# Deeper software pipelining of the mixer stage: layer-norm statistics one group further ahead, later output normalisation, and an earlier start for the key projections of the next stage

A Trainium2 kernel in raw Bass, reviewed for correctness before it was run.

## The reference

~~~python
import numpy as np
import jax
import jax.numpy as jnp
def _softmax(x, axis=-1):
    return jax.nn.softmax(x, axis=axis)
def _gelu(x):
    return jax.nn.gelu(x, approximate=True)
def _silu(x):
    return jax.nn.silu(x)
def _sigmoid(x):
    return jax.nn.sigmoid(x)
def _layernorm(x, axis=-1, eps=1e-05):
    m = jnp.mean(x, axis=axis, keepdims=True)
    v = jnp.var(x, axis=axis, keepdims=True)
    return (x - m) / jnp.sqrt(v + eps)
def _scatter_add(tgt, idx, src, axis=0):
    return tgt.at[idx].add(src)
def _segment_sum(src, seg, n):
    return jax.ops.segment_sum(src, seg, n)
kernel_name = 'mk_decoder_postln_d1_seqx_r4_eae3f8'
def setup_inputs(seed: int=0):
    np.random.seed(seed)
    _w = jnp.asarray
    def _rec_inputs():
        import jax
        import jax.numpy as jnp
        _rk = jax.random.key(seed)
        x = 7.22e-05 + 1 * jax.random.normal(jax.random.fold_in(_rk, 1), (64, 128, 256), jnp.float32)
        _lenS = 128 - jax.random.randint(jax.random.fold_in(_rk, 7), (64,), 0, max(1, 128 // 4) + 1, jnp.int32)
        _lenS2 = 128 - jax.random.randint(jax.random.fold_in(_rk, 8), (64,), 0, max(1, 128 // 4) + 1, jnp.int32)
        _ctx_768P = jax.random.normal(jax.random.fold_in(_rk, 11), (64, 16, 192), jnp.float32)
        _ctx_768c = jax.random.dirichlet(jax.random.fold_in(_rk, 511), 0.3 * jnp.ones((16,), jnp.float32), (64, 128))
        _ctx_768t = jnp.einsum('bsk,bkd->bsd', _ctx_768c, _ctx_768P)
        _ctx_768t = _ctx_768t * jax.lax.rsqrt(jnp.mean(jnp.square(_ctx_768t)) + 1e-12) * 0.953939
        ctx_768 = 2.09791e-05 + 1.00001 * (_ctx_768t + 0.3 * jax.random.normal(jax.random.fold_in(_rk, 611), (64, 128, 192), jnp.float32))
        return (x, ctx_768)
    x, ctx_768 = _rec_inputs()
    def _L0_attn_setup():
        import jax, jax.numpy as jnp
        import numpy as np
        LN_EPS = 1e-05
        def _layernorm(x, gamma, beta):
            mu = jnp.mean(x, axis=-1, keepdims=True)
            var = jnp.var(x, axis=-1, keepdims=True)
            return (x - mu) * jax.lax.rsqrt(var + LN_EPS) * gamma + beta
        key = jax.random.key(seed)
        ks = jax.random.split(key, 6)
        B, T, C = (4, 1024, 256)
        xavier = float(np.sqrt(6.0 / (C + C)))
        inp = {'x': jax.random.normal(ks[0], (B, T, C), dtype=jnp.float32), 'time_decay': jnp.zeros((C,), dtype=jnp.float32), 'time_first': jnp.ones((C,), dtype=jnp.float32), 'Wk': jax.random.uniform(ks[1], (C, C), jnp.float32, -xavier, xavier), 'Wv': jax.random.uniform(ks[2], (C, C), jnp.float32, -xavier, xavier), 'Wr': jax.random.uniform(ks[3], (C, C), jnp.float32, -xavier, xavier), 'Wo': jax.random.uniform(ks[4], (C, C), jnp.float32, -xavier, xavier), 'ln_gamma': jnp.ones((C,), dtype=jnp.float32), 'ln_beta': jnp.zeros((C,), dtype=jnp.float32)}
        return inp
    _L0_attn_all = _L0_attn_setup()
    _L0_attn_in = {k: v for k, v in _L0_attn_all.items() if k in ('time_decay', 'time_first', 'Wk', 'Wv', 'Wr', 'Wo', 'ln_gamma', 'ln_beta')}
    del _L0_attn_all
    def _L0_xattn_setup():
        import jax, jax.numpy as jnp
        import numpy as np
        HEADS = 8
        DIM_HEAD = 64
        SCALE = DIM_HEAD ** (-0.5)
        key = jax.random.key(seed)
        ks = jax.random.split(key, 7)
        b, n, m = (4, 512, 256)
        qd, cd, inner = (256, 192, HEADS * DIM_HEAD)
        s = lambda fan_in: 1.0 / np.sqrt(fan_in)
        return {'x': jax.random.normal(ks[0], (b, n, qd), jnp.float32), 'context': jax.random.normal(ks[1], (b, m, cd), jnp.float32), 'Wq': jax.random.normal(ks[2], (qd, inner), jnp.float32) * s(qd), 'Wk': jax.random.normal(ks[3], (cd, inner), jnp.float32) * s(cd), 'Wv': jax.random.normal(ks[4], (cd, inner), jnp.float32) * s(cd), 'Wout': jax.random.normal(ks[5], (inner, qd), jnp.float32) * s(inner), 'bout': jax.random.normal(ks[6], (qd,), jnp.float32) * 0.01}
    _L0_xattn_all = _L0_xattn_setup()
    _L0_xattn_in = {k: v for k, v in _L0_xattn_all.items() if k in ('Wq', 'Wk', 'Wv', 'Wout', 'bout')}
    del _L0_xattn_all
    def _L0_ffn_setup():
        import jax, jax.numpy as jnp
        import numpy as np
        B, S, D = (2, 512, 256)
        E, G, K = (32, 8, 4)
        H, SH = (512, 512)
        CAP_FACTOR = 1.25
        def _l2norm(v):
            n = jnp.linalg.norm(v, axis=-1, keepdims=True)
            return v / jnp.maximum(n, 1e-12)
        key = jax.random.key(seed)
        ks = jax.random.split(key, 10)
        x = jax.random.normal(ks[0], (B, S, D), jnp.float32)
        group_centroids = jax.random.normal(ks[1], (G, D), jnp.float32) * 0.02
        expert_centroids = jax.random.normal(ks[2], (E, D), jnp.float32) * 0.02
        bias = jnp.zeros((E,), jnp.float32)
        sd_in = 1.0 / np.sqrt(D).astype(np.float32)
        sd_h = 1.0 / np.sqrt(H).astype(np.float32)
        wg = jax.random.normal(ks[3], (E, D, H), jnp.float32) * sd_in
        wu = jax.random.normal(ks[4], (E, D, H), jnp.float32) * sd_in
        wd = jax.random.normal(ks[5], (E, H, D), jnp.float32) * sd_h
        sg = jax.random.normal(ks[6], (D, SH), jnp.float32) * sd_in
        su = jax.random.normal(ks[7], (D, SH), jnp.float32) * sd_in
        sd_w = jax.random.normal(ks[8], (SH, D), jnp.float32) * sd_h
        return dict(x=x, group_centroids=group_centroids, expert_centroids=expert_centroids, bias=bias, wg=wg, wu=wu, wd=wd, sg=sg, su=su, sd=sd_w)
    _L0_ffn_all = _L0_ffn_setup()
    _L0_ffn_in = {k: v for k, v in _L0_ffn_all.items() if k in ('group_centroids', 'expert_centroids', 'bias', 'wg', 'wu', 'wd', 'sg', 'su', 'sd')}
    del _L0_ffn_all
    return {'x': x, 'ctx_768': ctx_768, 'L0_attn_time_decay': _L0_attn_in['time_decay'], 'L0_attn_time_first': _L0_attn_in['time_first'], 'L0_attn_Wk': _L0_attn_in['Wk'], 'L0_attn_Wv': _L0_attn_in['Wv'], 'L0_attn_Wr': _L0_attn_in['Wr'], 'L0_attn_Wo': _L0_attn_in['Wo'], 'L0_attn_ln_gamma': _L0_attn_in['ln_gamma'], 'L0_attn_ln_beta': _L0_attn_in['ln_beta'], 'L0_xattn_Wq': _L0_xattn_in['Wq'], 'L0_xattn_Wk': _L0_xattn_in['Wk'], 'L0_xattn_Wv': _L0_xattn_in['Wv'], 'L0_xattn_Wout': _L0_xattn_in['Wout'], 'L0_xattn_bout': _L0_xattn_in['bout'], 'L0_ffn_group_centroids': _L0_ffn_in['group_centroids'], 'L0_ffn_expert_centroids': _L0_ffn_in['expert_centroids'], 'L0_ffn_bias': _L0_ffn_in['bias'], 'L0_ffn_wg': _L0_ffn_in['wg'], 'L0_ffn_wu': _L0_ffn_in['wu'], 'L0_ffn_wd': _L0_ffn_in['wd'], 'L0_ffn_sg': _L0_ffn_in['sg'], 'L0_ffn_su': _L0_ffn_in['su'], 'L0_ffn_sd': _L0_ffn_in['sd']}
def reference(x, ctx_768, L0_attn_time_decay, L0_attn_time_first, L0_attn_Wk, L0_attn_Wv, L0_attn_Wr, L0_attn_Wo, L0_attn_ln_gamma, L0_attn_ln_beta, L0_xattn_Wq, L0_xattn_Wk, L0_xattn_Wv, L0_xattn_Wout, L0_xattn_bout, L0_ffn_group_centroids, L0_ffn_expert_centroids, L0_ffn_bias, L0_ffn_wg, L0_ffn_wu, L0_ffn_wd, L0_ffn_sg, L0_ffn_su, L0_ffn_sd):
    import jax
    import jax.numpy as jnp
    def _L0_attn_ref(x, time_decay, time_first, Wk, Wv, Wr, Wo, ln_gamma, ln_beta):
        import jax, jax.numpy as jnp
        import numpy as np
        LN_EPS = 1e-05
        def _layernorm(x, gamma, beta):
            mu = jnp.mean(x, axis=-1, keepdims=True)
            var = jnp.var(x, axis=-1, keepdims=True)
            return (x - mu) * jax.lax.rsqrt(var + LN_EPS) * gamma + beta
        B, T, C = x.shape
        xn = _layernorm(x, ln_gamma, ln_beta)
        k = jnp.einsum('btc,dc->btd', xn, Wk)
        v = jnp.einsum('btc,dc->btd', xn, Wv)
        r = jnp.einsum('btc,dc->btd', xn, Wr)
        td = jax.nn.sigmoid(time_decay)
        tf = jax.nn.sigmoid(time_first)
        kv = k * v
        t_idx = jnp.arange(T, dtype=x.dtype)[None, :, None]
        weighted_kv = kv * jnp.power(td[None, None, :], t_idx)
        csum = jnp.cumsum(weighted_kv, axis=1)
        shifted = jnp.concatenate([jnp.zeros((B, 1, C), dtype=x.dtype), csum[:, :-1]], axis=1)
        wkv = tf * kv + td * shifted
        out = jnp.einsum('btc,dc->btd', jax.nn.sigmoid(r) * wkv, Wo)
        return out
    def _L0_xattn_ref(x, context, Wq, Wk, Wv, Wout, bout):
        import jax, jax.numpy as jnp
        import numpy as np
        HEADS = 8
        DIM_HEAD = 64
        SCALE = DIM_HEAD ** (-0.5)
        b, n, _ = x.shape
        m = context.shape[1]
        q = (x @ Wq).reshape(b, n, HEADS, DIM_HEAD)
        k = (context @ Wk).reshape(b, m, HEADS, DIM_HEAD)
        v = (context @ Wv).reshape(b, m, HEADS, DIM_HEAD)
        sim = jnp.einsum('bihd,bjhd->bhij', q, k) * SCALE
        attn = jax.nn.softmax(sim, axis=-1)
        out = jnp.einsum('bhij,bjhd->bihd', attn, v).reshape(b, n, HEADS * DIM_HEAD)
        return out @ Wout + bout
    def _L0_ffn_ref(x, group_centroids, expert_centroids, bias, wg, wu, wd, sg, su, sd):
        import jax, jax.numpy as jnp
        import numpy as np
        B, S, D = (2, 512, 256)
        E, G, K = (32, 8, 4)
        H, SH = (512, 512)
        CAP_FACTOR = 1.25
        def _l2norm(v):
            n = jnp.linalg.norm(v, axis=-1, keepdims=True)
            return v / jnp.maximum(n, 1e-12)
        b, s, d = x.shape
        xf = x.reshape(-1, d)
        N = xf.shape[0]
        shared = jax.nn.silu(xf @ sg) * (xf @ su) @ sd
        xn = _l2norm(xf)
        group_scores = xn @ _l2norm(group_centroids).T
        n_top_groups = max(1, G // 2)
        _, top_group_idx = jax.lax.top_k(group_scores, n_top_groups)
        expert_scores = xn @ _l2norm(expert_centroids).T + bias
        expert_to_group = jnp.arange(E) // (E // G)
        sel = jnp.zeros((N, G), xf.dtype).at[jnp.arange(N)[:, None], top_group_idx].set(1.0)
        group_mask = sel[:, expert_to_group]
        masked = expert_scores * group_mask + (1.0 - group_mask) * -1000000000.0
        top_scores, top_idx = jax.lax.top_k(masked, K)
        gates = jax.nn.softmax(top_scores, axis=-1)
        capacity = max(1, int(N / E * K * CAP_FACTOR))
        flat_e = top_idx.reshape(-1)
        flat_g = gates.reshape(-1)
        tok = jnp.repeat(jnp.arange(N), K)
        onehot = jax.nn.one_hot(flat_e, E, dtype=jnp.int32)
        pos = jnp.cumsum(onehot, axis=0)[jnp.arange(N * K), flat_e] - 1
        keep = pos < capacity
        e_s = jnp.where(keep, flat_e, E)
        p_s = jnp.where(keep, pos, 0)
        buf = jnp.zeros((E + 1, capacity, d), xf.dtype).at[e_s, p_s].set(xf[tok])[:E]
        h = jax.nn.silu(jnp.einsum('ecd,edh->ech', buf, wg)) * jnp.einsum('ecd,edh->ech', buf, wu)
        out_e = jnp.einsum('ech,ehd->ecd', h, wd)
        gathered = out_e[flat_e, jnp.minimum(pos, capacity - 1)]
        contrib = gathered * (flat_g * keep.astype(xf.dtype))[:, None]
        routed = jnp.zeros_like(xf).at[tok].add(contrib)
        return (shared + routed).reshape(b, s, d)
    x = _layernorm(x + _L0_attn_ref(x, L0_attn_time_decay, L0_attn_time_first, L0_attn_Wk, L0_attn_Wv, L0_attn_Wr, L0_attn_Wo, L0_attn_ln_gamma, L0_attn_ln_beta), axis=-1)
    x = _layernorm(x + _L0_xattn_ref(x, ctx_768, L0_xattn_Wq, L0_xattn_Wk, L0_xattn_Wv, L0_xattn_Wout, L0_xattn_bout), axis=-1)
    x = _layernorm(x + _L0_ffn_ref(x, L0_ffn_group_centroids, L0_ffn_expert_centroids, L0_ffn_bias, L0_ffn_wg, L0_ffn_wu, L0_ffn_wd, L0_ffn_sg, L0_ffn_su, L0_ffn_sd), axis=-1)
    return x
_drawn_inputs = setup_inputs
def setup_inputs(seed=0):
    import zlib
    import numpy as np
    out = dict(_drawn_inputs(seed))
    spreads = {'L0_attn_time_decay': (0.0, 0.1),
     'L0_attn_time_first': (1.0, 0.2),
     'L0_attn_ln_gamma': (1.0, 0.2),
     'L0_attn_ln_beta': (0.0, 0.1),
     'L0_ffn_bias': (0.0, 0.1)}
    factors = {}
    for name, (base, spread) in spreads.items():
        noise = np.random.default_rng([zlib.crc32(name.encode()), seed]).standard_normal(out[name].shape)
        drawn = base * np.exp(spread * noise) if base else spread * noise
        out[name] = jnp.asarray(drawn.astype(out[name].dtype))
    for name, factor in factors.items():
        out[name] = (out[name] * factor).astype(out[name].dtype)
    return out
~~~

## The kernel before

This version passed the check below.

Parts that the change does not touch are left out, as marked.

~~~python
from contextlib import ExitStack
import concourse.bass as bass
from concourse import mybir
F32 = mybir.dt.float32
F32R = mybir.dt.float32r
I32 = mybir.dt.int32
U32 = mybir.dt.uint32
ALU = mybir.AluOpType
ACT = mybir.ActivationFunctionType
AX = mybir.AxisListType
P = 128
B, T, D = 64, 128, 256
TG = 4
NG = B // TG
GW = TG * T
GX = TG * D
DC = D // P
CD, CC = 192, 96
HEADS, DH = 8, 64
INNER = HEADS * DH
IC = INNER // P
HID = 512
HC = HID // P
E, G, K = 32, 8, 4
EG = E // G
NTOP = G // 2
CAP = int(B * T / E * K * 1.25)
TI, RT = 2, 128
SETW = TI * RT
NSET = -(-CAP // SETW)
ES = NSET * SETW
PARTS = -(-(E * NSET + 3) // P)
SLOTS = E * ES
FAR = 4 * SLOTS
SG = 3
RING = 4
EPS = 1e-5
SCALE = DH ** -0.5
NEG = 1e9
def rows(x, g, j=0, n=TG):
    return x[:, bass.ds(g * GX + j * D, n * D)]
def grouped(ap, n=TG):
    return ap.rearrange("p (t d) -> p t d", t=n)
def apart(eng, past):
    eng.sem_inc(past, 1)
ONE = 1
DMA = 16
def begin(eng, *counts, dma=()):
    for c in counts:
        eng.sem_inc(c, ONE)
    for c in dma:
        eng.sem_inc(c, DMA)
class Parts:
    def __init__(self, nc, ctx, tag):
        self.nc, self.ctx, self.tag = nc, ctx, tag
    def sb(self, name, shape, dt=F32):
        return self.ctx.enter_context(self.nc.sbuf_tensor(self.tag + name, shape, dt))
    def bank(self, name):
        return self.ctx.enter_context(self.nc.psum_tensor(self.tag + name, [P, 512], F32))
    def sem(self, name):
        return self.ctx.enter_context(self.nc.semaphore(self.tag + name))
# ... lines 62 to 70 left out
def mixer_stage(nc, k, dram):
    with ExitStack() as ctx:
# ... lines 73 to 79 left out
        FILLS, TABLES = 10, 4 + 3 * DC
# ... lines 81 to 94 left out
        ahead = {"q": k.wg, "k": k.wu_both, "v": k.wd_both}
        ah_rdy, al_rdy, a_done, a_act, cl_rdy = (p.sem(n) for n in ("ah", "al", "a_done", "a_act", "cl"))
        MOMENTS = TG + 1
        AH = {"k": 2, "c": 4, "q": 5, "v": 7}
        AL = {"zero": 2, "k": 4, "c": 5, "q": 6, "v": 8}
        AHEAD_BANKS = [("k", 0, bank_t[0]), ("k", 1, bank_t[1]), ("k", 2, bank_k), ("k", 3, bank_r),
                       ("v", 0, bank_v[0]), ("v", 1, bank_v[1]), ("v", 2, bank_t[0]), ("v", 3, bank_t[1])]
        high_rdy, low_rdy, off_done, xl_rdy = (p.sem(n) for n in ("high", "low", "off_done", "xl"))
        LOWS = 3 * DC + 3
        mv_rdy, rs_rdy = p.sem("mv"), p.sem("rs")
        xn_rdy, t_done, xnt_rdy = p.sem("xn"), p.sem("t_done"), p.sem("xnt")
        kvr_done, kv_rdy, sr_rdy = p.sem("kvr"), p.sem("kv"), p.sem("sr")
        w_rdy, run_rdy, wkv_rdy, y_rdy = p.sem("w"), p.sem("run"), p.sem("wkv"), p.sem("y")
        o_done, h_rdy, mv2_rdy = p.sem("o_done"), p.sem("h"), p.sem("mv2")
        x1_rdy, kc_rdy = p.sem("x1"), p.sem("kc")
        OUT = 4
        def at_least(g, n):
            return not isinstance(g, int) or g >= n
        def more(g, n=1):
            return not isinstance(g, int) or g + n < NG
        def periods(eng, period):
            period(0, 0)
            period(1, 1)
            with eng.Fori(1, NG // 2 - 1) as i:
                period(2 * i, 0)
                period(2 * i + 1, 1)
            period(NG - 2, 0)
            period(NG - 1, 1)
        with nc.Block() as block:
            @block.sync
            def _(sp):
                begin(sp, dma=(x_in, w_in,))
                sp.dma_start(grouped(rows(k.x, 0)), dram["x"].rearrange("b t d -> t b d")[:, 0:TG, :]).then_inc(x_in, 16)
                for n in "kvr":
                    sp.dma_start(w[n][:], dram["w" + n].rearrange("(c p) n -> p c n", p=P)).then_inc(w_in, 16)
                with nc.allow_non_contiguous_dma(reason="short vectors"):
                    for dst, src in ((k.gam, dram["gam"]), (k.bet, dram["bet"]), (td, dram["td"]), (tf, dram["tf"])):
                        sp.dma_start(dst[:], src.rearrange("(c p) -> p c", p=P)).then_inc(vec_in, 16)
                sp.dma_start(w["o"][:], dram["wo"].rearrange("(c p) n -> p c n", p=P)).then_inc(w_in, 16)
                sp.dma_start(cen[0:G], dram["gcen"]).then_inc(cen_in, 16)
                sp.dma_start(cen[G:G + E], dram["ecen"]).then_inc(cen_in, 16)
                sp.dma_start(k.ebias[:], dram["ebias"].rearrange("(a e) -> a e", a=1).to_broadcast([P, E])).then_inc(cen_in, 16)
                sp.dma_start(k.bout[:], dram["bout"].rearrange("(a e) -> a e", a=1).to_broadcast([P, D])).then_inc(cen_in, 16)
                with sp.Fori(1, NG) as g:
                    sp.wait_ge(x_in, DMA + 16 * g)
                    sp.dma_start(grouped(rows(k.x, g)),
# ... lines 141 to 150 left out
            def _(pe):
                begin(pe, t_done, kvr_done, o_done)
                def turn(g):
# ... lines 154 to 156 left out
                    for c in range(DC):
# ... lines 158 to 161 left out
                        last.then_inc(t_done, 1)
                def project_ahead(jobs):
                    for job in jobs:
                        kind, m, bank = AHEAD_BANKS[job]
# ... lines 166 to 177 left out
                        if kind == "k":
                            five = [(weight, token) for weight, token in
                                    with_context(ahead[kind], k.ct, slice(m * P, (m + 1) * P), slice(0, GW))]
                        else:
                            five = [(token, weight) for weight, token in
                                    with_context(ahead[kind], k.ct, slice(0, INNER), slice(m * T, (m + 1) * T))]
# ... lines 184 to 200 left out
                def mix(g, par, h):
# ... lines 202 to 209 left out
                    last.then_inc(o_done, 1)
                def period(g, par):
                    project(g, par, 0)
                    if isinstance(g, int) and g == 0:
# ... lines 214 to 217 left out
                        last.then_inc(cen_t, 1)
                    if more(g):
                        turn(g + 1)
                    project(g, par, 1)
# ... lines 222 to 225 left out
                    for i, n in enumerate("kvr"):
                        if n not in names:
                            continue
                        for c in range(DC):
                            for q in range(DC):
                                last = pe.matmul(bank_o[0][:, i * DC + c:i * DC + c + 1], w[n][:, q, c * P:(c + 1) * P],
                                                 k.bet[:, q:q + 1], start=(q == 0), stop=(q == DC - 1))
                    last.then_inc(off_done, 1)
                pe.wait_ge(w_in, DMA + 64)
                pe.wait_ge(vec_in, 64)
                offsets("kv")
                turn(0)
                offsets("r")
                pe.wait_ge(low_rdy, ONE + 3 * DC)
                periods(pe, period)
                project_ahead(range(2))
                mix(NG - 1, 1, 0)
                mix(NG - 1, 1, 1)
                project_ahead(range(2, 8))
            @block.scalar
            def _(act):
                begin(act, xn_rdy, xnt_rdy, sr_rdy, kc_rdy, x1_rdy, high_rdy)
                def high_ahead(n):
                    if n == "c":
                        act.wait_ge(k.c_in, 48)
                        for c in range(2):
                            act.activation(k.ct[:, 2 * c, :], k.ctx_raw[:, c, :], ACT.Copy).then_inc(ah_rdy, 1)
                    elif n == "q":
                        act.activation(k.wg[0][:], k.turned[n][:, 0:DC, :], ACT.Copy).then_inc(ah_rdy, 1)
                    else:
                        act.wait_ge(k.wp_in, 8 * 16)
                        for c in range(2):
                            act.activation(ahead[n][:, 2 * c, :], k.turned[n][:, c, :], ACT.Copy).then_inc(ah_rdy, 1)
                def empty_ahead(jobs):
                    for job in jobs:
                        kind, m, bank = AHEAD_BANKS[job]
                        act.wait_ge(a_done, job + 1)
                        act.activation(k.turned[kind][:, m, :], bank[:], ACT.Copy).then_inc(a_act, 1)
                def norm_in(g):
                    act.wait_ge(rs_rdy, ONE + 4 * (g + 1))
                    act.wait_ge(t_done, ONE + DC * g)
                    for j in range(TG):
# ... lines 268 to 276 left out
                def keys(g, c):
# ... lines 278 to 280 left out
                    act.activation(kc[:, c, :], bank_k[:], ACT.Identity, bias=offset["k"][:, c:c + 1]).then_inc(kc_rdy, 1)
                def gate(g, c):
                    act.wait_ge(kvr_done, ONE + 3 * DC * g + 3 * c + 3)
                    if at_least(g, 1):
                        act.wait_ge(y_rdy, ONE + DC * (g - 1) + c + 1)
                    act.activation(sr[:, c, :], bank_r[:], ACT.Sigmoid, bias=offset["r"][:, c:c + 1]).then_inc(sr_rdy, 1)
                def norm_out(g):
                    act.wait_ge(rs_rdy, ONE + 4 * (g + OUT + 1))
                    for j in range(TG):
                        last = act.activation(rows(k.x, g, j, 1), rows(k.x, g, j, 1), ACT.Identity,
                                              bias=off[:, TG + j:TG + j + 1], scale=rs[:, TG + j:TG + j + 1])
                    last.then_inc(x1_rdy, 1)
                def period(g, par):
                    keys(g, 0)
                    if not more(g):
                        high_ahead("k")
                        high_ahead("c")
                    gate(g, 0)
                    if more(g):
                        turned(g + 1, 1 - par)
                    else:
                        high_ahead("q")
                        high_ahead("v")
                    keys(g, 1)
                    gate(g, 1)
                    if more(g, 2):
                        norm_in(g + 2)
                    if at_least(g, 2):
                        norm_out(g - 2)
                def weights_high():
                    act.wait_ge(w_in, DMA + 64)
                    for n in "kvr":
                        for c in range(DC):
                            act.activation(parts[n][0][:, c, :], w[n][:, c, :], ACT.Identity, scale=k.gam[:, c:c + 1])\
                               .then_inc(high_rdy, 1)
                act.wait_ge(vec_in, 64)
                act.activation(k.td[:], td[:], ACT.Sigmoid).then_inc(sig, 1)
                act.activation(k.tf[:], tf[:], ACT.Sigmoid).then_inc(sig, 1)
                weights_high()
                norm_in(0)
                turned(0, 0)
                norm_in(1)
                act.wait_ge(low_rdy, ONE + LOWS)
                periods(act, period)
                empty_ahead(range(2))
                norm_out(NG - 2)
                empty_ahead((2, 3, 6, 7))
                norm_out(NG - 1)
            @block.gpsimd
            def _(pool):
                begin(pool, rs_rdy, w_rdy, y_rdy)
                def root(n, first, last):
                    if last > TG:
                        pool.wait_ge(mv2_rdy, ONE + MOMENTS * (n - OUT + 1))
                        if at_least(n, OUT + 1):
                            pool.wait_ge(x1_rdy, ONE + n - OUT)
                    if first < TG:
                        pool.wait_ge(mv_rdy, ONE + MOMENTS * (n + 1))
                        if at_least(n, 1):
                            pool.wait_ge(xn_rdy, ONE + n)
                    cols = slice(first, last)
                    apart(pool, k.past_pool)
                    pool.tensor_scalar(ve[:, cols], mv[:, cols, 1], EPS, None, ALU.add).then_inc(rs_rdy, 1)
                    pool.tensor_scalar(nm[:, cols], mv[:, cols, 0], -1.0, None, ALU.mult).then_inc(rs_rdy, 1)
                    pool.wait_ge(rs_rdy, ONE + 4 * n + 2)
                    pool.tensor_tensor(rs[:, cols], ve[:, cols], k.mhalf[:, cols], ALU.pow).then_inc(rs_rdy, 1)
                    pool.wait_ge(rs_rdy, ONE + 4 * n + 3)
                    pool.tensor_tensor(off[:, cols], nm[:, cols], rs[:, cols], ALU.mult).then_inc(rs_rdy, 1)
                def context_low():
                    pool.wait_ge(ah_rdy, AH["c"] - 1)
                    pool.tensor_tensor(k.ct[:, 1, :], k.ctx_raw[:, 0, :], k.ct[:, 0, :].bitcast(F32), ALU.subtract)\
                        .then_inc(cl_rdy, 1)
                def decayed(g, c):
                    pool.wait_ge(kv_rdy, ONE + DC * g + c + 1)
                    if at_least(g, 1):
                        pool.wait_ge(run_rdy, ONE + DC * (g - 1) + c + 1)
                    pool.tensor_tensor(k.wkv_in[:, c, 1:GW + 1].rearrange("p (b t) -> p b t", b=TG),
                                       kv[:, c, :].rearrange("p (b t) -> p b t", b=TG),
                                       k.decay[:, c, None, :].to_broadcast([P, TG, T]), ALU.mult).then_inc(w_rdy, 1)
                def gated(g, par, c):
                    pool.wait_ge(wkv_rdy, ONE + DC * g + c + 1)
                    pool.wait_ge(sr_rdy, ONE + DC * g + c + 1)
                    if at_least(g, 2):
                        pool.wait_ge(o_done, ONE + 2 * (g - 1))
                    pool.tensor_tensor(y[par][:, c, :], run[:, c, :], sr[:, c, :], ALU.mult).then_inc(y_rdy, 1)
                def period(g, par):
                    decayed(g, 0)
                    root(g + 2, 0 if more(g, 2) else TG, 2 * TG if at_least(g, 2) else TG)
                    if not more(g):
                        context_low()
                    decayed(g, 1)
                    gated(g, par, 0)
                    gated(g, par, 1)
                pool.memset(k.ident[:], 0.0).then_inc(fill, 1)
                pool.memset(k.before[:], 1.0).then_inc(fill, 1)
                pool.memset(k.ones[:], 1.0).then_inc(fill, 1)
                pool.memset(k.mhalf[:], -0.5).then_inc(fill, 1)
                pool.memset(half[:], 0.5).then_inc(fill, 1)
                pool.memset(k.keep[:], 1.0).then_inc(fill, 1)
                pool.wait_ge(fill, 6)
                pool.affine_select(out=k.ident[:], in_=k.ident[:], compare_op=ALU.not_equal, fill=1.0, base=0,
                                   pattern=[[-1, P]], channel_multiplier=1).then_inc(fill, 1)
                pool.affine_select(out=k.before[:], in_=k.before[:], compare_op=ALU.is_gt, fill=0.0, base=0,
                                   pattern=[[1, P]], channel_multiplier=-1).then_inc(fill, 1)
                pool.memset(k.keep[:].rearrange("p (b t) -> p b t", b=TG)[:, :, 0:1], 0.0).then_inc(fill, 1)
                pool.iota(k.iota_e[:], pattern=[[1, E]], base=0, channel_multiplier=0,
                          allow_small_or_imprecise_dtypes=True).then_inc(fill, 1)
                pool.wait_ge(fill, FILLS)
                root(0, 0, TG)
                pool.wait_ge(cent, 1)
                pool.tensor_tensor(nrm[:, 1:2], nrm[:, 0:1], half[0:G + E, :], ALU.pow).then_inc(fill, 1)
                root(1, 0, TG)
                pool.wait_ge(table, TABLES)
                periods(pool, period)
                root(NG - 2 + OUT, TG, 2 * TG)
                root(NG - 1 + OUT, TG, 2 * TG)
            @block.vector
            def _(dve):
                begin(dve, mv_rdy, kv_rdy, run_rdy, wkv_rdy, h_rdy, mv2_rdy, low_rdy, xl_rdy)
                def moments(g, first, roots, st, mv_s):
                    if at_least(g, 1):
                        dve.wait_ge(rs_rdy, ONE + 4 * roots)
                    apart(dve, k.past_dve)
                    for j in range(TG):
                        dve.bn_stats(st[:, j, :], rows(k.x, g, j, 1)).then_inc(mv_s, 1)
                    for j in range(TG):
                        dve.wait_ge(mv_s, ONE + MOMENTS * g + j + 1)
                        apart(dve, k.past_dve)
                        last = dve.bn_aggr(mv[:, first + j, :], st[:, j, :])
                    last.then_inc(mv_s, 1)
                def moments_in(g):
                    dve.wait_ge(x_in, DMA + 16 * (g + 1))
                    moments(g, 0, g, stat, mv_rdy)
                def moments_out(g):
                    dve.wait_ge(h_rdy, ONE + 2 * (g + 1))
                    moments(g, TG, g + OUT, stat2, mv2_rdy)
                def low_ahead(n):
                    if n == "c":
                        dve.wait_ge(ah_rdy, AH["c"])
                        dve.tensor_tensor(k.ct[DH:P, 2, :], k.ctx_raw[DH:P, 1, :], k.ct[DH:P, 2, :].bitcast(F32),
                                          ALU.subtract).then_inc(al_rdy, 1)
                    elif n == "q":
                        dve.wait_ge(ah_rdy, AH["q"])
                        dve.tensor_tensor(k.wg[1][:], k.turned["q"][:, 0:DC, :], k.wg[0][:].bitcast(F32), ALU.subtract)\
                           .then_inc(al_rdy, 1)
                    else:
                        dve.wait_ge(ah_rdy, AH[n])
                        for c, side in ((0, slice(0, P)), (1, slice(0, DH))):
                            dve.tensor_tensor(ahead[n][side, 2 * c + 1, :], k.turned[n][side, c, :],
                                              ahead[n][side, 2 * c, :].bitcast(F32), ALU.subtract).then_inc(al_rdy, 1)
                def empty_ahead(jobs):
                    for job in jobs:
                        kind, m, bank = AHEAD_BANKS[job]
# ... lines 434 to 462 left out
                    dve.tensor_tensor_scan(run[:, c, :], k.keep[:], k.wkv_in[:, c, 0:GW], 0.0,
                                           ALU.mult, ALU.add).then_inc(run_rdy, 1)
                    dve.wait_ge(run_rdy, ONE + DC * g + c + 1)
                    dve.scalar_tensor_tensor(run[:, c, :], kv[:, c, :], k.tf[:, c:c + 1], run[:, c, :],
                                             ALU.mult, ALU.add).then_inc(wkv_rdy, 1)
                def residual(g, h):
                    dve.wait_ge(o_done, ONE + 2 * g + h + 1)
                    dve.tensor_tensor(rows(k.x, g, 2 * h, 2), bank_o[h][:], rows(k.x, g, 2 * h, 2), ALU.add)\
                       .then_inc(h_rdy, 1)
                def period(g, par):
                    if at_least(g, 2):
                        residual(g - 2, 0)
                        residual(g - 2, 1)
                        moments_out(g - 2)
                    keyed(g, 0)
                    if more(g, 2):
                        moments_in(g + 2)
                    if not more(g):
                        low_ahead("k")
                        low_ahead("c")
                    summed(g, 0)
                    if isinstance(g, int) and g == 0:
                        centroids_kept()
                    keyed(g, 1)
                    if more(g):
                        turned_low(g + 1, 1 - par)
                    else:
                        low_ahead("q")
                    summed(g, 1)
                def decays():
                    dve.wait_ge(sig, 2)
                    dve.wait_ge(fill, FILLS)
# ... lines 495 to 516 left out
                    dve.tensor_copy(k.cent[:], bank_o[1][:, 0:DC * (G + E)].rearrange("p (c e) -> p c e", c=DC))\
                       .then_inc(cent, 1)
                dve.memset(zero[:], 0.0).then_inc(table, 1)
                dve.memset(k.count[:], 0.0).then_inc(table, 1)
                dve.memset(k.wkv_in[:], 0.0).then_inc(table, 1)
                for n in "kv":
                    dve.memset(ahead[n][DH:P, 3, :].bitcast(F32), 0.0).then_inc(al_rdy, 1)
                moments_in(0)
                weights_low()
                moments_in(1)
                centroid_squares()
                turned_low(0, 0)
                offsets_kept()
                decays()
                centroids_normed()
                dve.wait_ge(low_rdy, ONE + LOWS)
                periods(dve, period)
                residual(NG - 2, 0)
                residual(NG - 2, 1)
                low_ahead("v")
                moments_out(NG - 2)
                residual(NG - 1, 0)
                residual(NG - 1, 1)
                moments_out(NG - 1)
                empty_ahead((4, 5))
class Plan:
    def __init__(self, k, p):
        self.k, self.done = k, 0
        self.taken, self.n_items, self.more = (p.sb(n, [P, E]) for n in ("taken", "n_items", "more"))
        self.ones, self.upto, self.whole = (p.sb(n, [P, E]) for n in ("p_ones", "upto", "whole"))
        self.item, self.col = p.sb("item", [P, PARTS]), p.sb("col", [P, PARTS, 4])
# ... lines 548 to 561 left out
    def count_items(self, dve, bank):
        taken, n_items, more, ones, upto = self.taken, self.n_items, self.more, self.ones, self.upto
        then = self.stepper(dve)
        dve.wait_ge(self.total, 1)
        then(dve.tensor_scalar(taken[:], bank[:, 0:E], float(CAP), None, ALU.min))
        then(dve.tensor_scalar(n_items[:], taken[:], 0.0, None, ALU.is_gt))
        for s in range(1, NSET):
            then(dve.tensor_scalar(more[:], taken[:], float(s * SETW), None, ALU.is_gt))
            then(dve.tensor_tensor(n_items[:], n_items[:], more[:], ALU.add))
        then(dve.memset(ones[:], 1.0))
        then(dve.tensor_tensor_scan(upto[:], ones[:], n_items[:], 0.0, ALU.mult, ALU.add))
    def list_items(self, dve, part):
        n_items, more, upto, whole, item = self.n_items, self.more, self.upto, self.whole, self.item
        then = self.stepper(dve)
        dve.wait_ge(self.item_rdy, 1)
        col, col_i = self.col[:, part, :], self.col_i[:, part, :]
        then(dve.tensor_scalar(whole[:], upto[:], item[:, part:part + 1], None, ALU.is_le))
        then(dve.tensor_reduce(col[:, 0:1], whole[:], AX.X, ALU.add))
        then(dve.tensor_tensor(more[:], n_items[:], whole[:], ALU.mult))
        then(dve.tensor_reduce(col[:, 1:2], more[:], AX.X, ALU.add))
        then(dve.tensor_tensor(col[:, 2:3], item[:, part:part + 1], col[:, 1:2], ALU.subtract))
        then(dve.tensor_scalar(col[:, 2:3], col[:, 2:3], float(SETW), None, ALU.mult))
# ... lines 584 to 597 left out
def attention_stage(nc, k, dram):
    with ExitStack() as ctx:
# ... lines 600 to 639 left out
        with ExitStack() as odd:
            qt, kt = ([k.turned[t], odd.enter_context(nc.sbuf_tensor(f"a_{n}1", [P, IC, GW], F32))]
# ... lines 642 to 652 left out
        xb_rdy, stat_rdy, mv_rdy, ve_rdy = p.sem("xb"), p.sem("stat"), p.sem("mv"), p.sem("ve")
        rs_rdy, x2_rdy, x2_out, xs_in = p.sem("rs"), p.sem("x2"), p.sem("x2_out"), p.sem("xs_in")
        rxs_in, nms_rdy, nrm_rdy, ex_rdy = p.sem("rxs_in"), p.sem("nms"), p.sem("nrm"), p.sem("ex")
        step, mask_rdy, slot_rdy, dif_rdy = p.sem("step"), p.sem("mask"), p.sem("slot"), p.sem("dif")
        far_rdy = p.sem("far_rdy")
        scattered, tok_rdy = p.sem("scattered"), p.sem("tok")
        COUNTED = K + TG
        blank_rdy, blanked, half_rdy = p.sem("blank_rdy"), p.sem("blanked"), p.sem("half_rdy")
        INVERTED, GROUPED, CHOSEN, STEPS = 2, 11, 15, 23
# ... lines 662 to 668 left out
        WIN = 8 * 16
        FILL = [[[("t", 0, 0), ("t", 1, 1)], [("q", 0, 0), ("q", 1, 1)], [("rp", 0, 0), ("q", 2, 1)]],
# ... lines 671 to 683 left out
        FULL = [sum(bank == i for _, _, bank in whole("any")) for i in range(2)]
# ... lines 685 to 692 left out
        def ended(g, kind):
            return [(i, before(g, i) + max(upto(g, kind, m) for k_, m, j in whole(g) if (k_, j) == (kind, i)))
                    for i in range(2)]
        def groups(eng, slot):
            for b in range(TG):
                slot(0, 0, b)
            def two(i):
                for par in (1, 0):
                    g = 2 * i + (1 if par else 2)
                    for b in range(TG):
                        slot(g, par, b)
            two(0)
            with eng.Fori(1, (NG - 2) // 2) as i:
                two(i)
            for b in range(TG):
                slot(NG - 1, 1, b)
        def ahead(g, par, b):
            return (g, par, b + 1) if b < TG - 1 else (g + 1, 1 - par, 0)
        def is_last(g, b):
            return isinstance(g, int) and g == NG - 1 and b == TG - 1
        with nc.Block() as block:
            @block.sync
            def _(sp):
# ... lines 716 to 733 left out
                def store(g):
# ... lines 735 to 737 left out
                    apart(sp, k.past_sp)
                    if not isinstance(g, int) or g:
                        for i in range(2):
                            sp.wait_ge(a_done[i], ONE + before(g + 1, i) + upto(g + 1, "rt", i))
                            apart(sp, k.past_sp)
                    if not isinstance(g, int) or g < NG - 1:
                        sp.dma_start(rxs[:], grouped(rows(k.x, g))).then_inc(rxs_in, 16)
                    sp.dma_start(k.x2_d[bass.ds(g * GW, GW), :].rearrange("(b t) d -> t b d", b=TG),
# ... lines 746 to 756 left out
                turnover(1)
                with sp.Fori(2, (NG - 2) // 2) as i:
                    turnover(i)
                def store_shared(n):
# ... lines 761 to 776 left out
            def _(pe):
                begin(pe, *a_done, s_done, t_done, v_done, o_done)
                def fill(g, par, b, f):
                    for kind, m, i in jobs(g, b, f):
                        out = bank_a[i]
                        pe.wait_ge(a_out[i], ONE + before(g, i) + upto(g, kind, m) - 1)
                        if kind == "t":
# ... lines 784 to 786 left out
                            for j in range(TG):
                                row = rows(k.x, 0, j, 1) if first else xs[:, j, :]
                                last = pe.transpose(out[:, j * P:(j + 1) * P], row[:, m * P:(m + 1) * P], k.ident[:])
                        elif kind == "q":
# ... lines 791 to 807 left out
                        elif kind == "rt":
                            ends = isinstance(g, int) and g == NG + 1
                            if ends:
                                pe.wait_ge(x2_rdy, ONE + NG)
                            else:
                                pe.wait_ge(rxs_in, DMA + 16 * (g - 2 + 1))
                            for j in range(TG):
                                row = rows(k.x, NG - 1, j, 1) if ends else rxs[:, j, :]
                                last = pe.transpose(out[:, j * P:(j + 1) * P], row[:, m * P:(m + 1) * P], k.ident[:])
                        elif kind == "rs":
                            pe.wait_ge(a_out[0], ONE + before(g, 0) + upto(g, "rt", 0))
                            pe.wait_ge(a_out[1], ONE + before(g, 1) + upto(g, "rt", 1))
                            for j in range(TG):
                                for c in range(DC):
                                    last = pe.matmul(out[:, j * (G + E):(j + 1) * (G + E)], rxt[:, c, j * T:(j + 1) * T],
                                                     k.cent[:, c, :], start=(c == 0), stop=(c == DC - 1))
                        else:
                            pe.wait_ge(mask_rdy, ONE + COUNTED * (g - 3 + 1))
                            pe.matmul(out[:, 0:TG * E], k.before[:], mask[:].rearrange("p t e -> p (t e)"),
# ... lines 827 to 1056 left out
            def _(pool):
# ... lines 1058 to 1082 left out
                def rstd(g, first=False):
# ... lines 1084 to 1089 left out
                    if not first:
                        pool.wait_ge(x2_rdy, ONE + g)
                    pool.tensor_tensor(rs[:], ve[:], k.mhalf[:, 0:TG], ALU.pow).then_inc(rs_rdy, 1)
                    pool.wait_ge(rs_rdy, ONE + g + 1)
                    pool.tensor_tensor(off[:], nms[:], rs[:], ALU.mult).then_inc(nms_rdy, 1)
                def norms(g, first=False):
# ... lines 1096 to 1413 left out
def expert_stage(nc, k, dram):
    with ExitStack() as ctx:
# ... lines 1416 to 1442 left out
        ROUNDS = E * NSET // 2
        NP = TI // 2
        assert NP == 1
        OUT = ONE + 2 * TI
# ... lines 1447 to 1450 left out
        PIECES = [(raw_g, wg, 0), (raw_g, wg, 1), (raw_u, wu, 0), (raw_u, wu, 1)]
        assert len(PIECES) == HC == 4 and DC == 2
        def at_least(w, n):
            return not isinstance(w, int) or w >= n
        def items_of(eng):
            return eng.value_load(k.plan[0:1, 2:3], min_val=1, max_val=E * NSET)
        def rounds(eng, first, again):
            n = items_of(eng)
            first()
# ... lines 1460 to 1464 left out
        with nc.Block() as block:
# ... lines 1466 to 1539 left out
            def _(pool):
# ... lines 1541 to 1550 left out
                def put_rows(w, a):
                    pool.wait_ge(out_rdy, OUT + TI * (w + 1))
                    apart(pool, k.past_pool)
                    for n in range(TI):
# ... lines 1555 to 1585 left out
            def _(pe):
# ... lines 1587 to 1608 left out
                def down(w, a):
                    pe.wait_ge(hl_rdy, ONE + HC * (w + 1))
                    pe.wait_ge(dl_rdy, ONE + HC * (w + 1))
                    for h in range(NP):
                        if at_least(w, 1):
                            pe.wait_ge(out_rdy, OUT + TI * w)
                        for t in (2 * h, 2 * h + 1):
                            rows_ = slice(t * RT, (t + 1) * RT)
# ... lines 1617 to 1637 left out
            def _(act):
                begin(act, xh_rdy, sg_rdy, hh_rdy, wh_rdy, dh_rdy)
                def weights_high(w, par, i, m):
                    raw, high, c = PIECES[m]
                    if m in (0, 2):
                        act.wait_ge((g_in if m == 0 else u_in)[par], DMA + 16 * (i + 1))
                        if at_least(w, 2):
                            act.wait_ge(u_done, ONE + HC * (w - 1))
# ... lines 1646 to 1686 left out
            def _(dve):
# ... lines 1688 to 1716 left out
                def gated(w, a, i):
                    dve.wait_ge(dest_in[a], DMA + 16 * (i + 1))
                    gate = dest[a][:].bitcast(F32)
                    for n in range(TI):
                        if n % 2 == 0:
                            dve.wait_ge(d_done, ONE + NP * w + n // 2 + 1)
                        dve.tensor_scalar(out[a][:, n, :], bank_d[0:RT, (n % 2) * D:(n % 2 + 1) * D],
                                          gate[:, n, 2:3], None, ALU.mult).then_inc(out_rdy, 1)
                def first():
                    for m in range(HC):
# ... lines 1727 to 1738 left out
def combine_stage(nc, k, dram):
    with ExitStack() as ctx:
# ... lines 1741 to 1761 left out
        MOMENTS = TG + 1
        LAG = RING + 1
# ... lines 1764 to 1768 left out
        PLACES = [SG, SG + 1]
# ... lines 1770 to 1773 left out
        FULL = [q for q, g in enumerate(PLACES) if g >= SG]
        NF = len(FULL)
# ... lines 1776 to 1783 left out
        with nc.Block() as block:
# ... lines 1785 to 1815 left out
            def _(pool):
                begin(pool, rs_rdy, acc_rdy)
                def rstd(q):
# ... lines 1819 to 1822 left out
                    apart(pool, k.past_pool)
                    pool.tensor_scalar(ve[a][:], mv[a][:, :, 1], EPS, None, ALU.add).then_inc(rs_rdy, 1)
                    pool.tensor_scalar(nm[a][:], mv[a][:, :, 0], -1.0, None, ALU.mult).then_inc(rs_rdy, 1)
                    pool.wait_ge(rs_rdy, ONE + 4 * q + 2)
                    pool.tensor_tensor(rs[a][:], ve[a][:], k.mhalf[:, 0:TG], ALU.pow).then_inc(rs_rdy, 1)
                    pool.wait_ge(rs_rdy, ONE + 4 * q + 3)
                    pool.tensor_tensor(off[a][:], nm[a][:], rs[a][:], ALU.mult).then_inc(rs_rdy, 1)
                def parts(q):
                    a = q % 2
# ... lines 1832 to 1897 left out
            def _(act):
# ... lines 1899 to 1909 left out
                def normed(q):
                    a = q % 2
                    act.wait_ge(rs_rdy, ONE + 4 * (q + 1))
                    if q not in FULL and q >= RING:
                        act.wait_ge(stored[q % RING], DMA + 16 * (q // RING))
# ... lines 1915 to 1938 left out
            def _(dve):
# ... lines 1940 to 1959 left out
                def moments(q):
# ... lines 1961 to 1965 left out
                    if q >= 2:
                        dve.wait_ge(rs_rdy, ONE + 4 * (q - 1))
                    apart(dve, k.past_dve)
                    for j in range(TG):
# ... lines 1970 to 2000 left out
def build(nc, dram):
    with ExitStack() as ctx:
        def sb(name, shape, dt=F32):
            return ctx.enter_context(nc.sbuf_tensor(name, shape, dt))
# ... lines 2005 to 2011 left out
        k.past_dve, k.past_pool, k.past_sp = (ctx.enter_context(nc.semaphore(f"past_{n}")) for n in ("dve", "pool", "sp"))
        k.x2_d = nc.dram_tensor("x2_rows", [B * T + SETW, D], F32).ap()
        k.part_d = nc.dram_tensor("part_rows", [B * T * K + (E + 1) * SETW, D], F32).ap()
        k.plan = sb("plan", [1, 4 * P * PARTS], I32)
        k.plan_d = nc.dram_tensor("item_list", [P * PARTS, 4], I32).ap()
        k.slot_tok = nc.dram_tensor("slot_token", [SLOTS + SETW, 3], I32).ap()
# ... lines 2018 to 2021 left out
        k.shared_d = nc.dram_tensor("shared_rows", [SG * GW, D], F32).ap()
        with ExitStack() as early:
            def kept(name, shape):
                return early.enter_context(nc.sbuf_tensor(name, shape, F32))
# ... lines 2026 to 2028 left out
            k.ct = early.enter_context(nc.sbuf_tensor("a_ct", [P, 3, GW], F32R))
            k.wp_in, k.c_in = (early.enter_context(nc.semaphore(n)) for n in ("wp_in", "c_in"))
            with ExitStack() as mixing:
                k.decay, k.keep, k.wkv_in = (mixing.enter_context(nc.sbuf_tensor(n, shape, F32)) for n, shape in (
# ... lines 2033 to 2036 left out
        k.xs_in = [ctx.enter_context(nc.semaphore(f"xs_in{i}")) for i in range(RING)]
        expert_stage(nc, k, dram)
        combine_stage(nc, k, dram)
_AS_THEY_ARE = {
# ... lines 2041 to 2046 left out
_TRANSPOSED = {"wk": "L0_attn_Wk", "wv": "L0_attn_Wv", "wr": "L0_attn_Wr", "wo": "L0_attn_Wo"}
def kernel(**inputs):
# ... lines 2049 to 2056 left out
    dram = {n: nc.dram_tensor(f"in_{n}", a.shape, mybir.dt.from_np(a.dtype), kind="ExternalInput").ap()
            for n, a in arrays.items()}
    dram["out"] = nc.dram_tensor("out_rows", (B, T, D), F32, kind="ExternalOutput").ap()
# ... lines 2060 to 2063 left out
~~~

## The change

The mixer stage is rescheduled so that its engines wait for each other less. Input moments and their reciprocal roots now run three groups ahead, output normalisation runs three groups behind, and `OUT` becomes 5 so that one root call still serves an input group and an output group. `bn_stats` starts before the earlier root has drained, and only `bn_aggr` waits until Pool has read `mv`. Four periods at each end are unrolled, and four context-key projections, rather than two, are issued before the last output mix.

~~~diff
--- before.py
+++ after.py
@@ -106,21 +106,21 @@
         kvr_done, kv_rdy, sr_rdy = p.sem("kvr"), p.sem("kv"), p.sem("sr")
         w_rdy, run_rdy, wkv_rdy, y_rdy = p.sem("w"), p.sem("run"), p.sem("wkv"), p.sem("y")
         o_done, h_rdy, mv2_rdy = p.sem("o_done"), p.sem("h"), p.sem("mv2")
         x1_rdy, kc_rdy = p.sem("x1"), p.sem("kc")
-        OUT = 4
+        OUT = 5
         def at_least(g, n):
             return not isinstance(g, int) or g >= n
         def more(g, n=1):
             return not isinstance(g, int) or g + n < NG
         def periods(eng, period):
-            period(0, 0)
-            period(1, 1)
-            with eng.Fori(1, NG // 2 - 1) as i:
+            for g in range(4):
+                period(g, g % 2)
+            with eng.Fori(2, NG // 2 - 2) as i:
                 period(2 * i, 0)
                 period(2 * i + 1, 1)
-            period(NG - 2, 0)
-            period(NG - 1, 1)
+            for g in range(NG - 4, NG):
+                period(g, g % 2)
         with nc.Block() as block:
             @block.sync
             def _(sp):
                 begin(sp, dma=(x_in, w_in,))
@@ -237,12 +237,12 @@
                 turn(0)
                 offsets("r")
                 pe.wait_ge(low_rdy, ONE + 3 * DC)
                 periods(pe, period)
-                project_ahead(range(2))
+                project_ahead(range(4))
                 mix(NG - 1, 1, 0)
                 mix(NG - 1, 1, 1)
-                project_ahead(range(2, 8))
+                project_ahead(range(4, 8))
             @block.scalar
             def _(act):
                 begin(act, xn_rdy, xnt_rdy, sr_rdy, kc_rdy, x1_rdy, high_rdy)
                 def high_ahead(n):
@@ -301,13 +301,13 @@
                     else:
                         high_ahead("q")
                         high_ahead("v")
                     keys(g, 1)
-                    gate(g, 1)
                     if more(g, 2):
                         norm_in(g + 2)
-                    if at_least(g, 2):
-                        norm_out(g - 2)
+                    gate(g, 1)
+                    if at_least(g, 3):
+                        norm_out(g - 3)
                 def weights_high():
                     act.wait_ge(w_in, DMA + 64)
                     for n in "kvr":
                         for c in range(DC):
@@ -321,11 +321,12 @@
                 turned(0, 0)
                 norm_in(1)
                 act.wait_ge(low_rdy, ONE + LOWS)
                 periods(act, period)
-                empty_ahead(range(2))
+                norm_out(NG - 3)
+                empty_ahead(range(4))
                 norm_out(NG - 2)
-                empty_ahead((2, 3, 6, 7))
+                empty_ahead((6, 7))
                 norm_out(NG - 1)
             @block.gpsimd
             def _(pool):
                 begin(pool, rs_rdy, w_rdy, y_rdy)
@@ -364,12 +365,13 @@
                         pool.wait_ge(o_done, ONE + 2 * (g - 1))
                     pool.tensor_tensor(y[par][:, c, :], run[:, c, :], sr[:, c, :], ALU.mult).then_inc(y_rdy, 1)
                 def period(g, par):
                     decayed(g, 0)
-                    root(g + 2, 0 if more(g, 2) else TG, 2 * TG if at_least(g, 2) else TG)
                     if not more(g):
                         context_low()
                     decayed(g, 1)
+                    if more(g, 3) or at_least(g, 2):
+                        root(g + 3, 0 if more(g, 3) else TG, 2 * TG if at_least(g, 2) else TG)
                     gated(g, par, 0)
                     gated(g, par, 1)
                 pool.memset(k.ident[:], 0.0).then_inc(fill, 1)
                 pool.memset(k.before[:], 1.0).then_inc(fill, 1)
@@ -389,21 +391,22 @@
                 root(0, 0, TG)
                 pool.wait_ge(cent, 1)
                 pool.tensor_tensor(nrm[:, 1:2], nrm[:, 0:1], half[0:G + E, :], ALU.pow).then_inc(fill, 1)
                 root(1, 0, TG)
+                root(2, 0, TG)
                 pool.wait_ge(table, TABLES)
                 periods(pool, period)
                 root(NG - 2 + OUT, TG, 2 * TG)
                 root(NG - 1 + OUT, TG, 2 * TG)
             @block.vector
             def _(dve):
                 begin(dve, mv_rdy, kv_rdy, run_rdy, wkv_rdy, h_rdy, mv2_rdy, low_rdy, xl_rdy)
                 def moments(g, first, roots, st, mv_s):
-                    if at_least(g, 1):
-                        dve.wait_ge(rs_rdy, ONE + 4 * roots)
                     apart(dve, k.past_dve)
                     for j in range(TG):
                         dve.bn_stats(st[:, j, :], rows(k.x, g, j, 1)).then_inc(mv_s, 1)
+                    if at_least(g, 1):
+                        dve.wait_ge(rs_rdy, ONE + 4 * (roots - 1) + 2)
                     for j in range(TG):
                         dve.wait_ge(mv_s, ONE + MOMENTS * g + j + 1)
                         apart(dve, k.past_dve)
                         last = dve.bn_aggr(mv[:, first + j, :], st[:, j, :])
@@ -474,10 +477,10 @@
                         residual(g - 2, 0)
                         residual(g - 2, 1)
                         moments_out(g - 2)
                     keyed(g, 0)
-                    if more(g, 2):
-                        moments_in(g + 2)
+                    if more(g, 3):
+                        moments_in(g + 3)
                     if not more(g):
                         low_ahead("k")
                         low_ahead("c")
                     summed(g, 0)
@@ -528,8 +531,9 @@
                 turned_low(0, 0)
                 offsets_kept()
                 decays()
                 centroids_normed()
+                moments_in(2)
                 dve.wait_ge(low_rdy, ONE + LOWS)
                 periods(dve, period)
                 residual(NG - 2, 0)
                 residual(NG - 2, 1)
~~~

## The check

The check is the build for the chip, then a run in the instruction-level simulator with its race detector on. The run must end, and the outputs must be finite and agree with the reference within bounds. The ways it can end:

A. it passes
B. a data race: two accesses to the same memory (SBUF, PSUM or DRAM) that nothing orders, a PSUM bank conflict among them
C. a semaphore race: a wait that different increments can meet, or an increment or clear that is not ordered with a wait and can change what the wait sees
D. deadlock or hang: instructions wait on each other for ever, whether the build finds the cycle, the simulator stops, or the run times out
E. NaN or inf turns up in an output or on the way
F. wrong values: finite, but they differ from the reference by more than the check allows
G. a read of memory that was never written or still holds another tile's data, or an access out of bounds
H. the build refuses the kernel: no space, an operand or instruction that the hardware rules do not allow, or a check of the builder such as low-precision accumulation
I. the chip stops the program with an error

## The review, before the run

NG is 16.

**Periods.** Static 0–3, then `Fori(2, 6)` giving g = 4–11, then static 12–15. Every group runs once. In the loop, `more(g, 3)` needs g ≤ 12 and `at_least(g, 3)` needs g ≥ 3, so the symbolic "true" answers hold.

**Root numbering.** The prologue does roots 0, 1, 2. Period g does root g+3 (3–18), and the tail does 19 and 20. The condition `more(g, 3) or at_least(g, 2)` holds in every period, so each n adds its four increments in order. Output group g-2 uses root g+3 = (g-2)+5, which matches `OUT`. Inputs end at root 15; roots 16–18 begin at column TG.

**`mv`.** `bn_aggr` waits for `ONE + 4 * (roots - 1) + 2`, which means `ve` and `nm` of the previous root are complete. Those are the only readers of `mv`. Safe for both halves.

**`nm`, `rs`, `off`.** The weaker DVE wait no longer proves that the fourth operation of root n-1 ended. Root n still waits `xn_rdy >= ONE + n` or `x1_rdy >= ONE + n - OUT`. The norms behind those counts waited for `ONE + 4*n`, so the previous root is complete. `ve` is covered by Pool's own +3 wait.

**Cycles.**
- Pool root g+3 waits for ACT's `norm_in(g+2)` and `norm_out(g-3)`, both in ACT period g.
- Those two need only root g+2, from Pool period g-1, and `turn(g+1)`, which PE issues before `project(g, par, 1)`.
- `gate(g, 1)` needs `y_rdy` of group g-1.
- DVE's `moments_out(g-2)` and `moments_in(g+3)` both need root g+2.
- Prologue: root 2 needs `norm_in(1)`, which needs root 1 and `turn(0)`. `moments_in(2)` needs only the first half of root 1.
- No loop is found.

**Tail.** `norm_out` covers 0–12 in the periods, then 13, 14, 15 against roots 18, 19, 20. Root 19 needs `norm_out(13)`, which ACT issues before `empty_ahead(range(4))`. `a_done` is awaited in order 1–4, then 7, 8. Jobs 6 and 7 reuse `bank_t`, which ACT has already emptied.

**`mv_rdy` overshoot.** `bn_stats` of the next group may now raise `mv_rdy` while Pool still waits for the previous group. All increments come from DVE in order, and the existing per-j waits already rely on that order. The threshold still includes the earlier `bn_aggr`.

**`stat` and `stat2`.** These lost their guard. The old `rs_rdy` wait implied that the previous `bn_aggr` had finished reading `st` before `bn_stats` rewrote it. Between `moments_in(0)` and `moments_in(1)`, no visible wait proves this now. It is a write after a read on one in-order engine, not the stale read-after-write that the Trainium skill's page "VectorE: DVE Perf Modes" warns of. It should hold, unless the detector demands a semaphore here too.

**PSUM: the least trusted place.** `project_ahead(range(4))` now writes `bank_k` (job 2) and `bank_r` (job 3) before `mix(NG - 1, ...)`. Previously the `y_rdy` wait inside the mix implied that `keys(15, 1)` and `gate(15, 1)` had read those banks. Now `project_ahead` must wait for `kc_rdy` and `sr_rdy` itself, and its wait lines are not shown. If they are missing, PE writes a bank that ACT is reading, which is an unordered access. With such waits there is no deadlock, since the PE work that both ACT reads need is already issued. The explicit bank table and the careful style elsewhere favour explicit guards.

**Other points.** Arithmetic, shapes and allocations are unchanged. The moved `gate(g, 1)` delays release of `bank_r`. `project(g+1, ...)` could not have relied on ACT order for that bank before either.

Chances: A 0.57, B 0.28, C 0.03, D 0.05, E 0.01, F 0.03, G 0.01, H 0.01, I 0.01.

Forecast: A

## The result

The version failed with a data race.

~~~text
RaceCondition: Single-core race (core 0)
WRITE(m_stat) without proper synchronization with prior op READ(m_stat) which is DVE instruction #10, but this WRITE is only synchronized with DVE instructions through #9.
Prior Instruction I-1760 : DVE BNStatsAggregate out=[dt.float32@m_mv_set:[[16, 128], [1, 2]]] in=[dt.float32@m_stat_set:[[24, 128], [1, 6]]] 
Current Instruction I-1784 : DVE BNStats out=[dt.float32@m_stat_set:[[24, 128], [1, 6]]] in=[dt.float32@x_set+1024:[[16384, 128], [1, 256]]]  update:S[m_mv]++1
~~~

## The repair

A later version passed the same check. Against the failing version:

~~~diff
--- before.py
+++ after.py
@@ -395,18 +395,20 @@
                 root(2, 0, TG)
                 pool.wait_ge(table, TABLES)
                 periods(pool, period)
                 root(NG - 2 + OUT, TG, 2 * TG)
                 root(NG - 1 + OUT, TG, 2 * TG)
             @block.vector
             def _(dve):
                 begin(dve, mv_rdy, kv_rdy, run_rdy, wkv_rdy, h_rdy, mv2_rdy, low_rdy, xl_rdy)
                 def moments(g, first, roots, st, mv_s):
+                    if at_least(g, 1):
+                        dve.wait_ge(mv_s, ONE + MOMENTS * g)
                     apart(dve, k.past_dve)
                     for j in range(TG):
                         dve.bn_stats(st[:, j, :], rows(k.x, g, j, 1)).then_inc(mv_s, 1)
                     if at_least(g, 1):
                         dve.wait_ge(rs_rdy, ONE + 4 * (roots - 1) + 2)
                     for j in range(TG):
                         dve.wait_ge(mv_s, ONE + MOMENTS * g + j + 1)
                         apart(dve, k.past_dve)
                         last = dve.bn_aggr(mv[:, first + j, :], st[:, j, :])
~~~

## Why

**The fault.** `moments` used to open with `dve.wait_ge(rs_rdy, ONE + 4 * roots)`, ahead of the `bn_stats` loop. The change put a weaker wait, `ONE + 4 * (roots - 1) + 2`, between the `bn_stats` loop and the `bn_aggr` loop. That still protects `mv`. It no longer protects `st`, which the `bn_stats` of the new group overwrites before any wait in `moments`.

**The place.** The write reads `x_set+1024`. One group is `GX = TG * D = 1024` elements, so this is group 1, j = 0, and it writes the first six columns of `m_stat`. The prior read is a `BNStatsAggregate` from the same six columns into the first two of `m_mv`, which is `bn_aggr` with j = 0. The two belong to `moments_in(1)` and `moments_in(0)` in the DVE prologue.

**The numbers.** Before `moments_in(0)` DVE issues five memsets: `zero`, `k.count`, `k.wkv_in` and two on `ahead`. Four `bn_stats` follow as #6 to #9, so the first `bn_aggr` is #10.

The last wait visible on a DVE counter before the reported write is the one ahead of the fourth `bn_aggr`: `mv_s >= ONE + MOMENTS * 0 + 3 + 1 = 5`. The opening `ONE` and four `bn_stats` give 5, so it proves DVE complete through #9 and says nothing of any `bn_aggr`. This is the tool's "only synchronized with DVE instructions through #9". `weights_low()` lies in between and its lines are left out. By the message, no wait there proves #10.

**Why it passed before.** `moments_in(1)` waited, ahead of its `bn_stats`, for `rs_rdy >= 5`, the end of root 0. Root 0 had waited for `mv_rdy >= ONE + MOMENTS = 6`, and the sixth count comes from the last `bn_aggr` of group 0. The wait on Pool therefore also ordered DVE against its own earlier reads.

`apart(dve, k.past_dve)` only increments a semaphore. It did not prevent the report.

**The repair.** For g ≥ 1 it adds `dve.wait_ge(mv_s, ONE + MOMENTS * g)` before the `bn_stats` loop. Each group adds exactly five counts, all from DVE, and group g has added none yet. The value is therefore reached only when the last `bn_aggr` of group g-1 completes. For g = 1 it is 6.

This orders the two accesses by a real completion wait, so it cures what the detector reported. It waits only on DVE's own counter, so `bn_stats` can still start before Pool's root finishes, which was the purpose of moving the wait. Nothing else differs. `OUT = 5`, the moved roots, the moved `gate` and `project_ahead(range(4))` stayed and passed, so they played no part.

**What is not settled.** The run stopped at its first report. `moments_out` waits on `h_rdy`, which DVE's own `residual` raises after the previous `bn_aggr` on `stat2`, so `stat2` looks covered. From period 1 on, `moments_in` follows the `run_rdy` wait on DVE's own scan, so it looks covered too. The calls `moments_in(2)` and `moments_in(3)` depend on lines left out. The added wait covers every one of them.

## On a chip

Nothing shown demonstrates harm on a chip. The Trainium skill's page "VectorE: DVE Perf Modes" reports stale data for an unguarded read after a write on this engine, but measures no write after a read. Here three more `bn_aggr` and `weights_low()` also stand between the read and the overwrite, so stale or torn statistics look unlikely, and that is an inference.

## The review in hindsight

The review found the exact place: "Between `moments_in(0)` and `moments_in(1)`, no visible wait proves this now." It then closed the point with "It is a write after a read on one in-order engine" and "It should hold, unless the detector demands a semaphore here too", and forecast A. It forecast, without support, as though the race detector accepts issue order on one engine as ordering. The check is a run with that detector on, so the open "unless" was the question to decide.

The code gave the numbers. The last visible wait in `moments_in(0)` reaches 5, which counts the opening `ONE` and four `bn_stats`, and no `bn_aggr`. The sixth count, from the last `bn_aggr`, was proved, as far as the printed code shows, only through the `rs_rdy` wait that the change took away from its place.

The review also treated `stat` and `stat2` alike, though the `h_rdy` wait on DVE's own `residual` sets `stat2` apart.

The place it trusted least was `bank_k` and `bank_r` under `project_ahead(range(4))`. The passing version keeps that line, so the place was sound under the check. The guards there are left out, and the caution was fair.

## What to carry to other kernels

When a wait is moved or weakened, list every buffer it ordered, including those on the waiting engine itself. A wait on another engine's counter can be the only proof that this engine's own earlier reads have finished. For each buffer written again, compute what the waits before the write prove by count. In this run the race detector did not accept program order on DVE as ordering a write after a read. A wait on the engine's own completion count can restore that order without tying it to the other engine again; check that its value cannot be reached before the last read completes.
